# Start of the expert phase: bias load moved into routing, new chunk orders, tensor-engine warm-up and an interleaved prologue

A Trainium2 kernel in raw Bass, reviewed for correctness before it was run.

## The reference

~~~python
import numpy as np
import jax
import jax.numpy as jnp
def _softmax(x, axis=-1):
    return jax.nn.softmax(x, axis=axis)
def _gelu(x):
    return jax.nn.gelu(x, approximate=True)
def _silu(x):
    return jax.nn.silu(x)
def _sigmoid(x):
    return jax.nn.sigmoid(x)
def _layernorm(x, axis=-1, eps=1e-05):
    m = jnp.mean(x, axis=axis, keepdims=True)
    v = jnp.var(x, axis=axis, keepdims=True)
    return (x - m) / jnp.sqrt(v + eps)
def _scatter_add(tgt, idx, src, axis=0):
    return tgt.at[idx].add(src)
def _segment_sum(src, seg, n):
    return jax.ops.segment_sum(src, seg, n)
kernel_name = 'mk_macaron_d1_jaxref_r4_8cde1e'
def setup_inputs(seed: int=0):
    np.random.seed(seed)
    _w = jnp.asarray
    def _L0_attn_setup():
        import jax, jax.numpy as jnp
        import numpy as np
        D_MODEL, D_INNER, D_STATE, D_CONV, DT_RANK = (256, 512, 16, 4, 64)
        B, T = (2, 512)
        def rmsnorm(x):
            eps = jnp.asarray(jnp.finfo(x.dtype).eps, x.dtype)
            return x * jax.lax.rsqrt(jnp.mean(jnp.square(x), axis=-1, keepdims=True) + eps)
        def silu(x):
            return x * jax.nn.sigmoid(x)
        def mamba(xn, in_proj_w, conv_w, conv_b, x_proj_w, dt_proj_w, dt_proj_b, A_log, D, out_proj_w):
            b, t, _ = xn.shape
            xz = jnp.einsum('btd,ed->bte', xn, in_proj_w)
            x_in, z = jnp.split(xz, 2, axis=-1)
            x_pad = jnp.pad(x_in, ((0, 0), (D_CONV - 1, 0), (0, 0)))
            x_conv = sum((conv_w[:, k] * x_pad[:, k:k + t, :] for k in range(D_CONV))) + conv_b
            x_conv = silu(x_conv)
            x_dbl = jnp.einsum('bte,fe->btf', x_conv, x_proj_w)
            dt_low = x_dbl[..., :DT_RANK]
            B_ssm = x_dbl[..., DT_RANK:DT_RANK + D_STATE]
            C_ssm = x_dbl[..., DT_RANK + D_STATE:]
            dt = jax.nn.softplus(jnp.einsum('btr,er->bte', dt_low, dt_proj_w) + dt_proj_b)
            A = -jnp.exp(A_log)
            def step(h, inp):
                dt_t, B_t, C_t, u_t = inp
                dA = jnp.exp(dt_t[..., None] * A)
                h = h * dA + (dt_t * u_t)[..., None] * B_t[:, None, :]
                y = jnp.einsum('bes,bs->be', h, C_t)
                return (h, y)
            tm = lambda a: jnp.swapaxes(a, 0, 1)
            h0 = jnp.zeros((b, D_INNER, D_STATE), xn.dtype)
            _, ys = jax.lax.scan(step, h0, (tm(dt), tm(B_ssm), tm(C_ssm), tm(x_conv)))
            y = tm(ys) + x_conv * D
            y = y * silu(z)
            return jnp.einsum('bte,de->btd', y, out_proj_w)
        key = jax.random.key(seed)
        ks = jax.random.split(key, 12)
        s = 0.02
        A_log = jnp.log(jnp.broadcast_to(jnp.arange(1, D_STATE + 1, dtype=jnp.float32), (D_INNER, D_STATE)))
        return {'x': jax.random.normal(ks[0], (B, T, D_MODEL), jnp.float32), 'in_proj_w': jax.random.normal(ks[1], (2 * D_INNER, D_MODEL), jnp.float32) * s, 'conv_w': jax.random.normal(ks[2], (D_INNER, D_CONV), jnp.float32) * 0.2, 'conv_b': jax.random.normal(ks[3], (D_INNER,), jnp.float32) * s, 'x_proj_w': jax.random.normal(ks[4], (DT_RANK + 2 * D_STATE, D_INNER), jnp.float32) * s, 'dt_proj_w': jax.random.normal(ks[5], (D_INNER, DT_RANK), jnp.float32) * 0.1, 'dt_proj_b': jax.random.normal(ks[6], (D_INNER,), jnp.float32) * 0.1 - 4.0, 'A_log': A_log, 'D': jax.random.normal(ks[7], (D_INNER,), jnp.float32) * s, 'out_proj_w': jax.random.normal(ks[8], (D_MODEL, D_INNER), jnp.float32) * s, 'c_fc_w': jax.random.normal(ks[9], (2 * D_MODEL, D_MODEL), jnp.float32) * s, 'c_proj_w': jax.random.normal(ks[10], (D_MODEL, 2 * D_MODEL), jnp.float32) * s}
    _L0_attn_in = _L0_attn_setup()
    def _L0_ffn_setup():
        import math
        import jax, jax.numpy as jnp
        import numpy as np
        B, L, D, FF, E, K = (4, 512, 256, 1024, 8, 2)
        CAPACITY_FACTOR = 1.25
        T = B * L
        CAP = math.ceil(CAPACITY_FACTOR * T * K / E)
        key = jax.random.key(seed)
        ks = jax.random.split(key, 7)
        return {'h': jax.random.normal(ks[0], (B, L, D), dtype=jnp.float32), 'gate_w': 0.02 * jax.random.normal(ks[1], (E, D), dtype=jnp.float32), 'gate_b': jnp.zeros((E,), dtype=jnp.float32), 'W1': 0.02 * jax.random.normal(ks[2], (E, D, FF), dtype=jnp.float32), 'b1': jnp.zeros((E, FF), dtype=jnp.float32), 'W2': 0.02 * jax.random.normal(ks[3], (E, FF, D), dtype=jnp.float32), 'b2': jnp.zeros((E, D), dtype=jnp.float32)}
    _L0_ffn_in = _L0_ffn_setup()
    _d = {'L0_attn_x': _L0_attn_in['x'], 'L0_attn_in_proj_w': _L0_attn_in['in_proj_w'], 'L0_attn_conv_w': _L0_attn_in['conv_w'], 'L0_attn_conv_b': _L0_attn_in['conv_b'], 'L0_attn_x_proj_w': _L0_attn_in['x_proj_w'], 'L0_attn_dt_proj_w': _L0_attn_in['dt_proj_w'], 'L0_attn_dt_proj_b': _L0_attn_in['dt_proj_b'], 'L0_attn_A_log': _L0_attn_in['A_log'], 'L0_attn_D': _L0_attn_in['D'], 'L0_attn_out_proj_w': _L0_attn_in['out_proj_w'], 'L0_attn_c_fc_w': _L0_attn_in['c_fc_w'], 'L0_attn_c_proj_w': _L0_attn_in['c_proj_w'], 'L0_ffn_gate_w': _L0_ffn_in['gate_w'], 'L0_ffn_gate_b': _L0_ffn_in['gate_b'], 'L0_ffn_W1': _L0_ffn_in['W1'], 'L0_ffn_b1': _L0_ffn_in['b1'], 'L0_ffn_W2': _L0_ffn_in['W2'], 'L0_ffn_b2': _L0_ffn_in['b2']}
    _x0 = _d['L0_attn_x']
    _d['L0_attn_x'] = jax.random.normal(jax.random.fold_in(jax.random.key(seed), 1), (2, 2048, 256), dtype=_x0.dtype)
    del _x0
    return _d
def reference(L0_attn_x, L0_attn_in_proj_w, L0_attn_conv_w, L0_attn_conv_b, L0_attn_x_proj_w, L0_attn_dt_proj_w, L0_attn_dt_proj_b, L0_attn_A_log, L0_attn_D, L0_attn_out_proj_w, L0_attn_c_fc_w, L0_attn_c_proj_w, L0_ffn_gate_w, L0_ffn_gate_b, L0_ffn_W1, L0_ffn_b1, L0_ffn_W2, L0_ffn_b2):
    def _L0_attn_ref(x, in_proj_w, conv_w, conv_b, x_proj_w, dt_proj_w, dt_proj_b, A_log, D, out_proj_w, c_fc_w, c_proj_w):
        import jax, jax.numpy as jnp
        import numpy as np
        D_MODEL, D_INNER, D_STATE, D_CONV, DT_RANK = (256, 512, 16, 4, 64)
        B, T = (2, 512)
        def rmsnorm(x):
            eps = jnp.asarray(jnp.finfo(x.dtype).eps, x.dtype)
            return x * jax.lax.rsqrt(jnp.mean(jnp.square(x), axis=-1, keepdims=True) + eps)
        def silu(x):
            return x * jax.nn.sigmoid(x)
        def mamba(xn, in_proj_w, conv_w, conv_b, x_proj_w, dt_proj_w, dt_proj_b, A_log, D, out_proj_w):
            b, t, _ = xn.shape
            xz = jnp.einsum('btd,ed->bte', xn, in_proj_w)
            x_in, z = jnp.split(xz, 2, axis=-1)
            x_pad = jnp.pad(x_in, ((0, 0), (D_CONV - 1, 0), (0, 0)))
            x_conv = sum((conv_w[:, k] * x_pad[:, k:k + t, :] for k in range(D_CONV))) + conv_b
            x_conv = silu(x_conv)
            x_dbl = jnp.einsum('bte,fe->btf', x_conv, x_proj_w)
            dt_low = x_dbl[..., :DT_RANK]
            B_ssm = x_dbl[..., DT_RANK:DT_RANK + D_STATE]
            C_ssm = x_dbl[..., DT_RANK + D_STATE:]
            dt = jax.nn.softplus(jnp.einsum('btr,er->bte', dt_low, dt_proj_w) + dt_proj_b)
            A = -jnp.exp(A_log)
            def step(h, inp):
                dt_t, B_t, C_t, u_t = inp
                dA = jnp.exp(dt_t[..., None] * A)
                h = h * dA + (dt_t * u_t)[..., None] * B_t[:, None, :]
                y = jnp.einsum('bes,bs->be', h, C_t)
                return (h, y)
            tm = lambda a: jnp.swapaxes(a, 0, 1)
            h0 = jnp.zeros((b, D_INNER, D_STATE), xn.dtype)
            _, ys = jax.lax.scan(step, h0, (tm(dt), tm(B_ssm), tm(C_ssm), tm(x_conv)))
            y = tm(ys) + x_conv * D
            y = y * silu(z)
            return jnp.einsum('bte,de->btd', y, out_proj_w)
        x = x + mamba(rmsnorm(x), in_proj_w, conv_w, conv_b, x_proj_w, dt_proj_w, dt_proj_b, A_log, D, out_proj_w)
        h = rmsnorm(x)
        h = jnp.square(jax.nn.relu(jnp.einsum('btd,ed->bte', h, c_fc_w)))
        x = x + jnp.einsum('bte,de->btd', h, c_proj_w)
        return x
    def _L0_ffn_ref(h, gate_w, gate_b, W1, b1, W2, b2):
        import math
        import jax, jax.numpy as jnp
        import numpy as np
        B, L, D, FF, E, K = (4, 512, 256, 1024, 8, 2)
        CAPACITY_FACTOR = 1.25
        T = B * L
        CAP = math.ceil(CAPACITY_FACTOR * T * K / E)
        Bb, Ll, Dm = h.shape
        Tt = Bb * Ll
        x = h.reshape(Tt, Dm)
        logits = x @ gate_w.T + gate_b
        probs = jax.nn.softmax(logits, axis=-1)
        topk_prob, topk_idx = jax.lax.top_k(probs, K)
        y = jnp.zeros((Tt, Dm), dtype=h.dtype)
        n_slots = E * CAP
        for c in range(K):
            idx = topk_idx[:, c]
            prb = topk_prob[:, c]
            oh = jax.nn.one_hot(idx, E, dtype=jnp.int32)
            pos = jnp.take_along_axis(jnp.cumsum(oh, axis=0) - 1, idx[:, None], axis=1)[:, 0]
            keep = pos < CAP
            buf_idx = jnp.where(keep, idx * CAP + pos, n_slots)
            xbuf = jnp.zeros((n_slots, Dm), x.dtype).at[buf_idx].set(x, mode='drop')
            xb = xbuf.reshape(E, CAP, Dm)
            hmid = jax.nn.relu(jnp.einsum('ecd,edf->ecf', xb, W1) + b1[:, None, :])
            yb = jnp.einsum('ecf,efd->ecd', hmid, W2) + b2[:, None, :]
            ytok = yb.reshape(n_slots, Dm)[jnp.clip(buf_idx, 0, n_slots - 1)]
            y = y + ytok * (prb * keep.astype(prb.dtype))[:, None]
        return y.reshape(Bb, Ll, Dm)
    x = L0_attn_x
    x = x + 0.5 * _L0_ffn_ref(_layernorm(x, axis=-1), L0_ffn_gate_w, L0_ffn_gate_b, L0_ffn_W1, L0_ffn_b1, L0_ffn_W2, L0_ffn_b2)
    x = x + _L0_attn_ref(_layernorm(x, axis=-1), L0_attn_in_proj_w, L0_attn_conv_w, L0_attn_conv_b, L0_attn_x_proj_w, L0_attn_dt_proj_w, L0_attn_dt_proj_b, L0_attn_A_log, L0_attn_D, L0_attn_out_proj_w, L0_attn_c_fc_w, L0_attn_c_proj_w)
    x = x + 0.5 * _L0_ffn_ref(_layernorm(x, axis=-1), L0_ffn_gate_w, L0_ffn_gate_b, L0_ffn_W1, L0_ffn_b1, L0_ffn_W2, L0_ffn_b2)
    return x
_drawn_inputs = setup_inputs
def setup_inputs(seed=0):
    import zlib
    import numpy as np
    out = dict(_drawn_inputs(seed))
    spreads = {'L0_ffn_gate_b': (0.0, 0.1), 'L0_ffn_b1': (0.0, 0.1), 'L0_ffn_b2': (0.0, 0.1)}
    factors = {}
    for name, (base, spread) in spreads.items():
        noise = np.random.default_rng([zlib.crc32(name.encode()), seed]).standard_normal(out[name].shape)
        drawn = base * np.exp(spread * noise) if base else spread * noise
        out[name] = jnp.asarray(drawn.astype(out[name].dtype))
    for name, factor in factors.items():
        out[name] = (out[name] * factor).astype(out[name].dtype)
    return out
~~~

## The kernel before

This version passed the check below.

Parts that the change does not touch are left out, as marked.

~~~python
import math
import concourse.bass as bass
from concourse import mybir
from contextlib import ExitStack
FP32 = mybir.dt.float32
FP32R = mybir.dt.float32r
BF16 = mybir.dt.bfloat16
U32 = mybir.dt.uint32
ALU = mybir.AluOpType
ACT = mybir.ActivationFunctionType
AX = mybir.AxisListType
P = 128
TOKENS, D = 4096, 256
BATCH = 2
TT = TOKENS // P
DK = D // P
EXPERTS, FF, TOPK = 8, 1024, 2
CAP = 640
ROWS_E = TOPK * CAP
BLOCKS = EXPERTS * ROWS_E // P
CH = 256
CPE = ROWS_E // CH
CHT = CH // P
NCHUNK = EXPERTS * CPE
FK = FF // P
FP = FK // 2
DROPPED = 20000
LN_EPS = 1e-5
RMS_EPS = 1.1920928955078125e-07
DI, DS, DC, DR = 512, 16, 4, 64
EK = DI // P
CT = 512
CTT = CT // P
MCH = TOKENS // CT
XPR = DR + 2 * DS
W_IN, W_XP = 0, DK * 2 * DI
W_DT = W_XP + EK * XPR
W_OUT = W_DT + DI
W_FC = W_OUT + EK * D
W_PJ = W_FC + DK * 2 * D
W_ALL = W_PJ + EK * D
C_CW, C_CB, C_DB, C_D, C_AL, C_ALL = 0, 4, 5, 6, 7, 7 + DS
def sem_maker(nc, C, tag):
    def get(name, own=False):
        full = f"{tag}_{name}" if own else f"{tag[0]}_{name}"
        if full not in C["sems"]:
            C["sems"][full] = C["whole"].enter_context(nc.semaphore(full))
        return C["sems"][full]
    return get
def buf_maker(nc, ctx, tag):
    return lambda name, shape, dt=FP32: ctx.enter_context(nc.sbuf_tensor(f"{tag}_{name}", shape, dt))
# ... lines 52 to 58 left out
def choose(V, dve, link, C, B, ts, shifted, exp_ok, calls):
    n = ts.stop - ts.start
    bc = lambda a: a.unsqueeze(2).to_broadcast([P, n, EXPERTS])
    lg, pr, w1, red, sel, top = B["lg"][:, ts, :], B["pr"][:, ts, :], B["w1"][:, ts, :], B["red"][:, :, ts], C["sel"][:, :, ts], C["top"][:, :, ts]
    link(V.tensor_reduce(red[:, 0, :], lg, AX.X, ALU.max))
    V.tensor_tensor(lg, lg, bc(red[:, 0, :]), ALU.subtract).then_inc(shifted, 1)
    dve.wait_ge(exp_ok, calls)
    link(V.tensor_reduce(red[:, 1, :], lg, AX.X, ALU.add))
    link(V.reciprocal(red[:, 1, :], red[:, 1, :]))
    link(V.tensor_tensor(pr, lg, bc(red[:, 1, :]), ALU.mult))
    rank = C["rank"][:, :].unsqueeze(1).to_broadcast([P, n, EXPERTS])
    for c in range(TOPK):
        wc = top[:, c, :]
        link(V.tensor_reduce(wc, pr, AX.X, ALU.max))
        link(V.tensor_tensor(w1, pr, bc(wc), ALU.is_equal))
        link(V.tensor_tensor(w1, w1, rank, ALU.mult))
        link(V.tensor_reduce(sel[:, c, :], w1, AX.X, ALU.max))
        if c == 0:
            link(V.tensor_tensor(w1, w1, bc(sel[:, 0, :]), ALU.is_equal))
            link(V.scalar_tensor_tensor(pr, w1, -2.0, pr, ALU.mult, ALU.add))
def route(nc, tag, X, C, PS, R, raw, W1, W2, xrows, sums, x_dram):
    ctx = ExitStack()
    with ctx:
        sem, sb = sem_maker(nc, C, tag), buf_maker(nc, ctx, tag)
        st = sb("stats", [P, TT, 6])
        small = sb("small", [P, 6, TT])
        mean, rstd, dif, mhalf = small[:, 0, :], small[:, 1, :], small[:, 2, :], small[:, 3, :]
        NX = 4
        xn = sb("xn", [P, NX, CTT, D])
        xnT = sb("xnT", [P, 2, DK, 4 * P])
        lg = sb("lg", [P, TT, EXPERTS])
        pr = sb("pr", [P, TT, EXPERTS])
        w1 = sb("w1", [P, TT, EXPERTS])
        w2 = sb("w2", [P, TT, EXPERTS])
        red = sb("red", [P, 4, TT])
        oh = sb("oh", [P, TOPK, EXPERTS, TT])
# ... lines 95 to 114 left out
        GT, NH = 4, 4
# ... lines 116 to 135 left out
        QUARTERS, HALVES = 4, 2
        Q = TT // QUARTERS
        @block.sync
        def _(sp):
            def store(h):
                for g in range(NX):
                    sp.wait_ge(xn_ok, h * NX + (g + 1))
                    sp.dma_start(xrows[bass.ds(h * (NX * 4 * P) + g * 4 * P, 4 * P), 0:D].rearrange("(t p) d -> p t d", p=P),
                                 xn[:, g, :, :]).then_inc(xn_out[g], 16)
            if x_dram is None:
                sp.wait_ge(xn_ok, 1)
                sp.dma_start(xrows[TOKENS - CT:TOKENS, 0:D].rearrange("(t p) d -> p t d", p=P), xn[:, 0, :, :]).then_inc(xn_out[0], 16)
            else:
                for h in range(HALVES):
# ... lines 150 to 154 left out
                            sp.wait_ge(xn_out[g], h * 16)
                            sp.sem_inc(xn_free, 1)
                    store(h)
                for g in range(NX):
                    sp.wait_ge(xn_out[g], HALVES * 16)
            for q in range(4):
                load_quarter(sp, W1, W2, raw, 0, q).then_inc(sem_maker(nc, C, "e" + tag[1])(f"wraw{q}"), 16)
            for q in range(QUARTERS):
                sp.dma_start(sums[q * Q * P:(q + 1) * Q * P, :].rearrange("(t p) d -> p t d", p=P),
                             X[:, q * Q:(q + 1) * Q, :]).then_inc(based, 16)
            sp.wait_ge(w_ok, 1)
            sp.dma_start(xrows[:, D:D + TOPK].rearrange("(t p) c -> p t c", p=P), halves[:, :, :]).then_inc(w_out, 16)
            sp.wait_ge(based, 16 * QUARTERS)
            sp.wait_ge(w_out, 16)
            if x_dram is None:
                sp.wait_ge(xn_out[0], 16)
        @block.vector
        def _(dve):
            V = nc.vector
            link = chain(dve, dch)
            V.memset(zrow[:, :], 0.0).then_inc(zero_set, 1)
            V.memset(mhalf, -0.5)
            if x_dram is not None:
                V.memset(ones[:, :], 1.0 / D).then_inc(mean_set, 1)
                dve.wait_ge(mean_ok, 1)
                V.tensor_tensor(C["gate"][:, :, :], C["gate"][:, :, :],
                                PS[:, 6, 0:EXPERTS].unsqueeze(1).to_broadcast([P, DK, EXPERTS]), ALU.subtract).then_inc(centred, 1)
            link(V.memset(runs[:, :, :, :], 1.0))
            V.memset(runs[:, :, :, 0], 0.0)
# ... lines 184 to 190 left out
            def statistics(q):
# ... lines 192 to 195 left out
                LINKS = 6
# ... lines 197 to 274 left out
        def _(gp):
            G = nc.gpsimd
# ... lines 277 to 296 left out
        def _(act):
# ... lines 298 to 302 left out
            else:
                for h in range(HALVES):
                    for pair in range(0, NX, 2):
                        for g in range(2):
                            act.wait_ge(tp_ok, h * NX + (pair + g + 1 + TP0))
                            nc.scalar.activation(xnT[:, g, :, :], PS[:, 2 * g:2 * g + 2, :], ACT.Copy).then_inc(xnT_ok, 1)
                        for g in range(2):
                            act.wait_ge(lgp_ok, h * NX + (pair + g + 1))
                            nc.scalar.activation(lg[:, bass.ds(h * (NX * 4) + (pair + g) * 4, 4), :],
                                                 PS[:, 4 + g, 0:4 * EXPERTS].rearrange("p (t e) -> p t e", e=EXPERTS),
# ... lines 313 to 327 left out
        def _(pe):
# ... lines 329 to 335 left out
            for h in range(HALVES if x_dram is not None else 0):
                for pair in range(0, NX, 2):
                    for g in range(2):
                        pe.wait_ge(x_in[(h * NX + pair + g) // 2], 16)
                        for k in range(DK):
                            for a in range(4):
# ... lines 342 to 344 left out
                    for g in range(2):
                        pe.wait_ge(xnT_ok, h * NX + (pair + g + 1))
                        if h + pair + g == 0:
                            pe.wait_ge(centred, 1)
                        pe.wait_ge(lg_ok, h * NX + (pair + g + 1))
                        for a in range(4):
                            for k in range(DK):
# ... lines 352 to 356 left out
            ohf = ohb[:, :, :, :].rearrange("p c e t -> p (c e t)")
            nc.tensor.matmul(PS[:, 0, :], C["upper"][:, :], ohf, start=True, stop=True)
            nc.tensor.matmul(PS[:, 1, :], C["onesb"][:, :], ohf, start=True, stop=True).then_inc(cum_ok, 1)
            pe.sem_inc(hot_used, HU0)
            pe.wait_ge(zero_set, 1)
            both, second = PS[:, 2, 0:2 * BLOCKS], PS[:, 2, 2 * BLOCKS:3 * BLOCKS]
            edge = lambda **flags: nc.tensor.matmul(PS[:, 2, 0:3 * BLOCKS], zrow[:, 0:P], zrow[:, 0:3 * BLOCKS], **flags)
            edge(start=True, stop=False)
            for i in range(TT // (NH * GT)):
                for g in range(NH):
# ... lines 367 to 369 left out
                        for c in range(TOPK):
                            if c == 1:
                                nc.tensor.matmul(second, inlow[:, g, a, c, :], hot[:, g, a, c, :], start=False, stop=False)
                            last = nc.tensor.matmul(both, inlow[:, g, a, c, :], inblock[:, g, a, c, :, :].rearrange("p n s -> p (n s)"),
                                                    start=False, stop=False)
                    last.then_inc(hot_used, 1)
            edge(start=False, stop=True).then_inc(tab_ok, 1)
def load_quarter(sp, W1, W2, raw, e, q):
    if q < 2:
        return sp.dma_start(raw[:, q, :], W1[bass.ds(e, 1), q * P:(q + 1) * P, :].rearrange("o p f -> p (o f)"))
    src = W2[bass.ds(e, 1), (q - 2) * 4 * P:(q - 1) * 4 * P, :].rearrange("o (j p) d -> p (o j) d", p=P)
    return sp.dma_start(raw[:, q, :].rearrange("p (j d) -> p j d", d=D), src)
def experts(nc, tag, C, PS, R, raw, xrows, sums, W1, W2, b2):
    ctx = ExitStack()
    with ctx:
        sem, sb = sem_maker(nc, C, tag), buf_maker(nc, ctx, tag)
        wh = sb("wh", [P, 2, 4, FF], FP32R)
        wl = sb("wl", [P, 2, 4, FF], FP32R)
        xin = sb("xin", [P, CPE, CHT, D + TOPK])
        both_w = sb("both_w", [P, CHT, TOPK])
        wv = sb("wv", [P, CPE, CHT])
        xh = sb("xh", [P, 2, DK, CH], FP32R)
        xl = sb("xl", [P, 2, DK, CH], FP32R)
        u = sb("u", [P, FP, 2, CH])
        hh = sb("hh", [P, 2, FK, CH], FP32R)
        hl = sb("hl", [P, 2, FK, CH], FP32R)
        ysb = sb("ysb", [P, CPE, CHT, D])
        gix = sb("gix", [P, 2, CPE * CHT], U32)
        six = sb("six", [P, 2, CPE * CHT], U32)
        b2_all = sb("b2", [P, EXPERTS, D])
        b2_in = sem("b2_in")
        wraw = [sem(f"wraw{q}") for q in range(4)]
        wh_ok, wl_ok = sem("wh_ok"), sem("wl_ok")
        xin_ok = [sem(f"xin{b}", own=True) for b in range(CPE)]
        gx_ok, sx_ok, carried = sem("gx_ok"), sem("sx_ok"), sem("carried")
        xT_ok, xh_ok, xl_ok = sem("xT_ok"), sem("xh_ok"), sem("xl_ok")
        s1_ok, u_ok, hh_ok, hl_ok = sem("s1_ok"), sem("u_ok"), sem("hh_ok"), sem("hl_ok")
        y_ok, yb_ok, yw_ok, passed = sem("y_ok"), sem("yb_ok"), sem("yw_ok"), sem("passed")
        part_w, picked = sem("part_w"), sem("picked")
        stored, ysb_free = [sem(f"stored{b}", own=True) for b in range(CPE)], sem("ysb_free")
        block = ctx.enter_context(nc.Block())
        B_XT, B_S1, B_Y = 0, 1, 5
        TURN = 2 * CPE
        Y0, YB0, YF0 = 1, 2, CPE
        BEHIND = 3
        LANDED = 16 * CHT
        LEAD = 2
        SPARSE_FIRST = (4, 3, 2, 0, 1)
        def part(i, c):
            return c if (i, c // CPE) == (0, 0) else SPARSE_FIRST[c % CPE]
        def next_rows(eng, i, c, known):
            e = 2 * i + c // CPE
            if e not in known:
                known[e] = rows_of(eng, i, c // CPE)
            if c % CPE == CPE - 1 and e + 1 < EXPERTS:
                known[e + 1] = rows_of(eng, (e + 1) // 2, (e + 1) % 2)
        def chunks(eng, step):
            for i in range(EXPERTS // 2 - 1):
                for c in range(TURN):
                    step(i, c, False)
            for c in range(TURN):
                step(EXPERTS // 2 - 1, c, True)
        def rows_of(eng, i, e2):
            return eng.value_load(R["rows"][0:1, bass.ds(i * 2 + e2, 1)], min_val=0, max_val=ROWS_E)
# ... lines 434 to 436 left out
                return work()
            eng.sem_inc(passed, 1)
            with eng.If(known[2 * i + c // CPE] > j * CH):
                work()
            with eng.Else():
                for s, so_far, n in signal:
                    eng.wait_ge(s, so_far)
                    eng.sem_inc(s, n)
        @block.sync
        def _(sp):
            def load_w(e, q):
                load_quarter(sp, W1, W2, raw, e, q).then_inc(wraw[q], 16)
            sp.dma_start(b2_all[:, :, :].rearrange("p e d -> p (e d)"), b2.to_broadcast([P, EXPERTS * D])).then_inc(b2_in, 16)
            def step(i, c, last):
                e2, j = divmod(c, CPE)
                if j < 4 and not (last and e2 == 1):
                    sp.wait_ge(wl_ok, i * 8 + (4 * e2 + j + 1))
                    load_w(i * 2 + (e2 + 1), j)
            chunks(sp, step)
        @block.gpsimd
        def _(gp):
            G = nc.gpsimd
            last_token = gp.to_reg(TOKENS - 1)
            def indices(i, c, buffer, table, done):
                e = c // CPE
# ... lines 462 to 467 left out
            def gather(i, c):
                if c % CPE == 0:
                    indices(i, c, gix, "token", gx_ok)
                for t in range(CHT):
                    G.indirect_dma_start(out=xin[:, c % CPE, t, :], out_offset=None, in_=xrows, in_offset=column(gix, i, c, t),
                                         bounds_check=last_token, oob_is_err=False).then_inc(xin_ok[c % CPE], 16)
            def scatter(i, c):
                for t in range(CHT):
                    G.indirect_dma_start(out=sums, out_offset=column(six, i, c, t), in_=ysb[:, c % CPE, t, :], in_offset=None,
                                         compute_op=ALU.add, bounds_check=last_token, oob_is_err=False).then_inc(stored[c % CPE], 16)
            def settled(i, c):
                gp.wait_ge(stored[c % CPE], i * (2 * LANDED) + LANDED * (c // CPE + 1))
                gp.sem_inc(ysb_free, 1)
            def step(i, c, first=False, last=False):
                for ahead in range(LEAD + 1) if first and c == 0 else (LEAD,):
                    read = c + ahead
# ... lines 484 to 502 left out
            for c in range(BEHIND, TURN):
                step(EXPERTS // 2 - 1, c, last=True)
            for b in range(CPE):
                gp.wait_ge(stored[b], LANDED * EXPERTS)
        @block.tensor
        def _(pe):
            M = nc.tensor.matmul
            pe.sem_inc(y_ok, Y0)
            def turn(i, c, first=False):
                pe.wait_ge(xin_ok[c % CPE], i * (2 * LANDED) + LANDED * (c // CPE + 1))
                if not first:
                    pe.wait_ge(xl_ok, i * TURN + c)
                for k in range(DK):
                    for t in range(CHT):
                        last = nc.tensor.transpose(PS[:, B_XT, k * CH + t * P:k * CH + (t + 1) * P],
                                                   xin[:, c % CPE, t, k * P:(k + 1) * P], C["ident"][:, :])
                last.then_inc(xT_ok, 1)
            rows = {}
            def up(i, c, first=False):
                e2, j = divmod(c, CPE)
                w = e2 % 2
                if j == 0:
                    pe.wait_ge(wl_ok, i * 8 + (4 * e2 + 2))
                pe.wait_ge(xl_ok, i * TURN + (c + 1))
                if_taken(pe, rows, i, c, lambda: up_products(i, c, w, first), [(s1_ok, i * (TURN * FP) + c * FP, FP)])
            def up_products(i, c, w, first):
                for pair in range(FP):
                    if not first:
                        pe.wait_ge(u_ok, i * (TURN * FP) + ((c - 1) * FP + pair + 1))
                    for m in range(2):
                        f = slice((2 * pair + m) * P, (2 * pair + m + 1) * P)
                        terms = [(wx[:, w, k, f], rx[:, c % 2, k, :]) for k in range(DK)
                                 for wx, rx in ((wh, xh), (wh, xl), (wl, xh))]
                        for n, (a, r) in enumerate(terms):
                            last = M(PS[:, B_S1 + pair, m * CH:(m + 1) * CH], a, r, start=(n == 0), stop=(n == len(terms) - 1))
                    last.then_inc(s1_ok, 1)
            def down(i, c):
                e2, j = divmod(c, CPE)
                w = e2 % 2
                if j == 0:
                    pe.wait_ge(wl_ok, i * 8 + (4 * e2 + 4))
                pe.wait_ge(hl_ok, i * (TURN * FP) + (c + 1) * FP)
                pe.wait_ge(yb_ok, i * TURN + (c - 1 + YB0))
                if_taken(pe, rows, i, c, lambda: down_products(c, w), [(y_ok, i * TURN + (c + Y0), 1)])
            def down_products(c, w):
                for t in range(CHT):
                    ts = slice(t * P, (t + 1) * P)
                    terms = [(hx[:, c % 2, f, ts], wx[:, w, 2 + f // 4, (f % 4) * D:(f % 4 + 1) * D])
                             for f in range(FK) for hx, wx in ((hh, wh), (hl, wh), (hh, wl))]
                    for n, (a, r) in enumerate(terms):
                        last = M(PS[:, B_Y + c % 2, t * D:(t + 1) * D], a, r, start=(n == 0), stop=(n == len(terms) - 1))
                last.then_inc(y_ok, 1)
            turn(0, 0, first=True)
            turn(0, 1)
            up(0, 0, first=True)
            def step(i, c, last):
                next_rows(pe, i, c, rows)
                if not (last and c + 2 >= TURN):
                    turn(*((i, c + 2) if c + 2 < TURN else (i + 1, c + 2 - TURN)))
                if not (last and c + 1 >= TURN):
                    up(*((i, c + 1) if c + 1 < TURN else (i + 1, c + 1 - TURN)))
                down(i, c)
            chunks(pe, step)
        @block.scalar
        def _(act):
            A = nc.scalar.activation
            def split_w(e2, i, q):
                act.wait_ge(wraw[q], i * 32 + 16 * (e2 + 1))
                A(wh[:, e2 % 2, q, :], raw[:, q, :], ACT.Copy).then_inc(wh_ok, 1)
            def rows(i, c):
                act.wait_ge(xT_ok, i * TURN + (c + 1))
                A(xh[:, c % 2, :, :].rearrange("p k c -> p (k c)"), PS[:, B_XT, :], ACT.Copy).then_inc(xh_ok, 1)
            taken = {}
            def hidden(i, c):
                if_taken(act, taken, i, c, lambda: high(i, c), [(hh_ok, i * (TURN * FP) + c * FP, FP)])
            def high(i, c):
                for pair in range(FP):
                    act.wait_ge(u_ok, i * (TURN * FP) + (c * FP + pair + 1))
                    A(hh[:, c % 2, 2 * pair:2 * pair + 2, :], u[:, pair, :, :], ACT.Relu).then_inc(hh_ok, 1)
            for q in range(4):
                split_w(0, 0, q)
            rows(0, 0)
            rows(0, 1)
            hidden(0, 0)
            def step(i, c, last):
                e2, j = divmod(c, CPE)
                next_rows(act, i, c, taken)
                if not (last and c + 2 >= TURN):
                    act.wait_ge(s1_ok, i * (TURN * FP) + (c + 1) * FP)
                    rows(*((i, c + 2) if c + 2 < TURN else (i + 1, c + 2 - TURN)))
                act.wait_ge(y_ok, i * TURN + (c + Y0))
                if not (last and c + 1 >= TURN):
                    hidden(*((i, c + 1) if c + 1 < TURN else (i + 1, c + 1 - TURN)))
                if j >= 1 and not (last and e2 == 1):
                    split_w(*((1, i) if e2 == 0 else (0, i + 1)), j - 1)
            chunks(act, step)
        @block.vector
        def _(dve):
            V = nc.vector
            dve.sem_inc(yb_ok, YB0)
            dve.sem_inc(ysb_free, YF0)
            def split_w(e2, i, q):
                dve.wait_ge(wh_ok, i * 8 + (4 * e2 + q + 1))
                V.tensor_tensor(wl[:, e2 % 2, q, :], raw[:, q, :], wh[:, e2 % 2, q, :].bitcast(FP32), ALU.subtract).then_inc(wl_ok, 1)
            def rows(i, c):
                dve.wait_ge(xh_ok, i * TURN + (c + 1))
# ... lines 609 to 617 left out
            def hidden(i, c):
                if_taken(dve, taken, i, c, lambda: bias_and_low(i, c),
                         [(u_ok, i * (TURN * FP) + c * FP, FP), (hl_ok, i * (TURN * FP) + c * FP, FP)])
            def bias_and_low(i, c):
                e2 = c // CPE
                def bias(pair):
                    dve.wait_ge(s1_ok, i * (TURN * FP) + (c * FP + pair + 1))
                    b1 = C["b1"][:, bass.ds(i * (2 * FK) + (e2 * FK + 2 * pair), 2)]
                    V.tensor_tensor(u[:, pair, :, :], PS[:, B_S1 + pair, :].rearrange("p (m c) -> p m c", m=2),
                                    b1.unsqueeze(2).to_broadcast([P, 2, CH]), ALU.add).then_inc(u_ok, 1)
                def low(pair):
                    dve.wait_ge(hh_ok, i * (TURN * FP) + (c * FP + pair + 1))
                    V.scalar_tensor_tensor(hl[:, c % 2, 2 * pair:2 * pair + 2, :], u[:, pair, :, :], 0.0,
                                           hh[:, c % 2, 2 * pair:2 * pair + 2, :].bitcast(FP32), ALU.max, ALU.subtract).then_inc(hl_ok, 1)
                bias(0)
                for pair in range(1, FP):
                    bias(pair)
                    low(pair - 1)
                low(FP - 1)
            def out(i, c):
                e2 = c // CPE
                dve.wait_ge(y_ok, i * TURN + (c + 1 + Y0))
                dve.wait_ge(ysb_free, i * TURN + (c + 1))
                b2 = b2_all[:, bass.ds(i * 2 + e2, 1), :].rearrange("p o d -> p (o d)")
                V.tensor_tensor(ysb[:, c % CPE, :, :], PS[:, B_Y + c % 2, :].rearrange("p (t d) -> p t d", t=CHT),
                                b2.unsqueeze(1).to_broadcast([P, CHT, D]), ALU.add).then_inc(yb_ok, 1)
                dve.wait_ge(yb_ok, i * TURN + (c + 1 + YB0))
                for t in range(CHT):
                    y = ysb[:, c % CPE, t, :]
                    last = V.tensor_scalar(y, y, wv[:, c % CPE, t:t + 1], None, ALU.mult)
                last.then_inc(yw_ok, 1)
            for q in range(4):
                split_w(0, 0, q)
            rows(0, 0)
            rows(0, 1)
            hidden(0, 0)
            dve.wait_ge(b2_in, 16)
            def step(i, c, last):
                e2, j = divmod(c, CPE)
                next_rows(dve, i, c, taken)
                if not (last and c + 2 >= TURN):
                    dve.wait_ge(s1_ok, i * (TURN * FP) + (c + 1) * FP)
                    rows(*((i, c + 2) if c + 2 < TURN else (i + 1, c + 2 - TURN)))
                dve.wait_ge(y_ok, i * TURN + (c + Y0))
                if not (last and c + 1 >= TURN):
                    hidden(*((i, c + 1) if c + 1 < TURN else (i + 1, c + 1 - TURN)))
                out(i, c)
                if j >= 1 and not (last and e2 == 1):
                    split_w(*((1, i) if e2 == 0 else (0, i + 1)), j - 1)
            chunks(dve, step)
def mamba(nc, X, C, PS, sums, mamba_w, mamba_c, bc_dram, xrows):
    ctx = ExitStack()
    with ctx:
        sem, sb = sem_maker(nc, C, "m"), buf_maker(nc, ctx, "m")
        MW = sb("MW", [P, W_ALL])
        mc = sb("mc", [P, EK, C_ALL])
        A = sb("A", [P, EK, DS])
# ... lines 675 to 684 left out
        XI = sb("XI", [P, EK, DC - 1 + CT])
        U = sb("U", [P, 2, EK, CT])
        TH = sb("TH", [P, 6, CT])
# ... lines 688 to 693 left out
        XR = sb("XR", [P, CTT, D])
        XP = sb("XP", [P, CTT, D])
        ssq = sb("ssq", [P, CTT])
        SZ = sb("SZ", [P, 2, CTT, DI])
        YT = sb("YT", [P, 2, CT])
        DT = sb("DT", [P, EK, CT])
        DTU = sb("DTU", [P, EK, CT])
        NDB = 3
        dB = sb("dB", [P, NDB, 2, CT])
        NG = 4
        G = sb("G", [P, NG, 2, CT])
        HS = sb("HS", [P, 2, CT])
        ST = sb("ST", [P, DS, EK])
        NBC = 4
        BC = sb("BC", [P, NBC, 2, CT])
        sp1 = (XR[:, :, :].rearrange("p (j h) d -> p j (h d)", j=2), hT[:, :, :])
        XD = sb("XD", [P, CT])
        w_in, mc_in, dch, a_raw, a_ok, diag_ok = (sem(n) for n in ("w_in", "mc_in", "dch", "a_raw", "a_ok", "diag_ok"))
        var_ok, pow_ok, stat_ok, w_in2 = (sem(n) for n in ("var_ok", "pow_ok", "stat_ok", "w_in2"))
        CALLS = [(0, 1), (1, 1)] + [(n, 2) for n in range(2, MCH, 2)]
# ... lines 714 to 733 left out
        ROW_HOME = [(U, 0), (U, 1), (DTU, None), (DT, None)]
# ... lines 735 to 741 left out
        ROWS_AT = {
# ... lines 743 to 749 left out
        R_T, R_L = {6: 2, 7: 4}, {5: 6, 6: 7, 7: 2}
        GROUPS = [slice(0, 4 * CTT), slice(4 * CTT, 7 * CTT), slice(7 * CTT, TT)]
        CHOSEN = [slice(0, 7 * CTT), slice(7 * CTT, TT)]
        block = ctx.enter_context(nc.Block())
        B_H, B_Y, AHEAD = 2, 6, 2
        PAIRS = EK // 2
        STEPS = PAIRS * DS
        def on_pool(n, j):
            return j == 1 and n % 2 == 1 and n % DS < DS - 1
        SHARED = STEPS // 2 - PAIRS
        LAG = 2
# ... lines 761 to 774 left out
        ON_PE, ON_ACT, ON_DVE, ON_POOL = range(4)
        _ = None
        LATE = {
# ... lines 778 to 781 left out
        EARLY = {
# ... lines 783 to 788 left out
        BACK = {
# ... lines 790 to 795 left out
        RING = sorted((use for table in (LATE, EARLY, BACK) for use in table if table[use][ON_PE] is not None),
                      key=lambda use: [table[use][ON_PE] for table in (LATE, EARLY, BACK) if use in table][0])
        BANK = {use: n % 2 for n, use in enumerate(RING)}
        def uses(turn, bank):
            late, early, back = turn not in ("end",), turn not in ("end",), turn in ("mid", "last", "end")
            return [use for use in RING if BANK[use] == bank and (
# ... lines 802 to 811 left out
        F_FIRST, FIRST_BANK = {}, {}
# ... lines 813 to 817 left out
        ON_VECTOR = [("c", 2), ("c", 3)]
        FIRST = [("xr", 0)] + [use for use in F_FIRST if use[0] in "Tx"] + ON_VECTOR + [("c", 0), ("c", 1)] + [
# ... lines 820 to 844 left out
        SEND_AT, GATES_AT = 26, 28
        def run(eng, turn, front, back, last_yz, between=lambda p: None):
            for p in FIRST:
                front(p, 0, 0)
# ... lines 849 to 874 left out
        def _(sp):
            def load_sums(call):
                n, chunks = CALLS[call]
                sp.dma_start(X[:, n * CTT:(n + chunks) * CTT, :],
                             sums[n * CT:(n + chunks) * CT, :].rearrange("(t p) d -> p t d", p=P)).then_inc(landed[call], 16)
            load_sums(0)
            sp.dma_start(mc[:, :, :], mamba_c).then_inc(mc_in, 16)
# ... lines 882 to 886 left out
            def load(at, j):
# ... lines 888 to 897 left out
                src = bc_dram[k:k + 1, j, n % DS:n % DS + 1, :].rearrange("o q t -> (o q) t")
                sp.dma_start(BC[:, at % NBC, j, :], src.to_broadcast([P, CT])).then_inc((c_in if j else b_in)[at % NBC], 16)
            def send(k):
                wait_read(sp, k, ("xp", 0))
                sp.dma_start(bc_dram[bass.ds(k, 1), :, :, :].rearrange("o j s t -> (o j s) t"),
                             XD[DR:XPR, :]).then_inc(bc_out, 16)
            def front(p, k, par):
                if p == ("xp", 0):
                    send(k)
            def turn(k, par, has_front, has_back):
                sp.wait_ge(bc_out, k * 16 + 16)
                for p in range(PAIRS):
# ... lines 910 to 927 left out
        def _(pe):
            M = nc.tensor.matmul
# ... lines 930 to 1035 left out
            def between(p):
# ... lines 1037 to 1040 left out
                elif p == ("hT", 0):
# ... lines 1042 to 1044 left out
                    logits(6, PS[:, R_L[6], :]).then_inc(r_l, 1)
            def turn(k, par, has_front, has_back):
                for p in range(PAIRS):
                    for s in range(DS):
# ... lines 1049 to 1087 left out
        def _(act):
# ... lines 1089 to 1216 left out
            def rows(p):
# ... lines 1218 to 1225 left out
                else:
                    F(r_turned(c)[:, d, :], bank(p, MCH), ACT.Copy).then_inc(read(p, MCH), 1)
            def turn(k, par, has_front, has_back):
                if is_first(k):
                    for s in range(AHEAD):
# ... lines 1231 to 1257 left out
        def _(gp):
            G_ = nc.gpsimd
# ... lines 1260 to 1303 left out
            def weigh(k, n):
# ... lines 1305 to 1308 left out
                G_.tensor_tensor(G[:, n % NG, 1, :], HS[:, on_pool_before(n) % 2, :], BC[:, n % NBC, 1, :], ALU.mult).then_inc(p_ok, 1)
            def turn(k, par, has_front, has_back):
                for p in range(PAIRS):
                    es = slice(2 * p, 2 * p + 2)
# ... lines 1313 to 1335 left out
        def _(dve):
            V = nc.vector
# ... lines 1338 to 1350 left out
            LINKS = 10
# ... lines 1352 to 1406 left out
            def gated(k, p, par):
# ... lines 1408 to 1414 left out
                V.tensor_tensor(YT[:, :, :].rearrange(apart, d=P), PS[:, B_Y:B_Y + 2, :].rearrange(apart, d=P),
                                SZ[:, par, :, 2 * p * P:(2 * p + 2) * P].rearrange("p a (j d) -> p j a d", d=P), ALU.mult).then_inc(yz_ok, 1)
            def turn(k, par, has_front, has_back):
                for p in range(PAIRS):
                    for s in range(DS):
# ... lines 1420 to 1443 left out
                        V.tensor_tensor(ST[:, s, 2 * p:2 * p + last].bitcast(U32), PS[:, at:at + last, CT - 1].bitcast(U32),
                                        mask[:, bass.ds(k + 1, 1)].to_broadcast([P, last]), ALU.bitwise_and).then_inc(kept, 1)
                        if not on_pool(n, 1):
                            weigh(1)
# ... lines 1448 to 1450 left out
            R_LINKS = 6
# ... lines 1452 to 1469 left out
            def normal_rows(c):
# ... lines 1471 to 1474 left out
                last.then_inc(r_xn, 1)
            def scaled(out, raw, ts):
                factors = C["late"][:, 0, :] if ts.start >= 7 * CTT else r_rstd[:, ts]
                return V.tensor_tensor(out, raw, factors.unsqueeze(2).to_broadcast([P, ts.stop - ts.start, EXPERTS]), ALU.mult)
# ... lines 1479 to 1512 left out
def build(nc, x, gate, gate_b, b1, b2, w1, w2, mamba_w, mamba_c, out):
    ctx = ExitStack()
    with ctx:
        keep = buf_maker(nc, ctx, "keep")
        X = keep("X", [P, TT, D])
        C = {
            "whole": ctx, "sems": {},
            "ident": keep("ident", [P, P]), "upper": keep("upper", [P, P], BF16), "onesb": keep("onesb", [P, P], BF16),
            "gate": keep("gate", [P, DK, EXPERTS]), "gb": keep("gb", [P, EXPERTS]), "rank": keep("rank", [P, EXPERTS]),
            "region": keep("region", [P, EXPERTS]), "b1": keep("b1", [P, EXPERTS * FK]),
# ... lines 1523 to 1525 left out
        PS = ctx.enter_context(nc.psum_tensor("PS", [P, 8, 512], FP32))
        xrows = nc.dram_tensor("xrows", (TOKENS, D + TOPK), FP32, kind="Internal").ap()
        sums = nc.dram_tensor("sums", (TOKENS, D), FP32, kind="Internal").ap()
        setup(nc, C, gate, gate_b, b1, X, x)
        tokens_to_experts(nc, "0", X, C, PS, xrows, sums, w1, w2, b2, x)
        bc_dram = nc.dram_tensor("bc_rows", (MCH, 2, DS, CT), FP32, kind="Internal").ap()
        mamba(nc, X, C, PS, sums, mamba_w, mamba_c, bc_dram, xrows)
        clear(nc, C, ("r", "e"))
        tokens_to_experts(nc, "1", X, C, PS, xrows, out, w1, w2, b2, None)
def tokens_to_experts(nc, n, X, C, PS, xrows, sums, w1, w2, b2, x_dram):
    ctx = ExitStack()
    with ctx:
        sb = buf_maker(nc, ctx, f"layer{n}")
        R = dict(token=sb("token", [P, BLOCKS], U32), dest=sb("dest", [P, BLOCKS], U32),
                 rows=sb("rows", [P, EXPERTS], U32), pick=sb("pick", [P, BLOCKS, TOPK]))
        raw = sb("raw", [P, 4, FF])
        route(nc, "r" + n, X, C, PS, R, raw, w1, w2, xrows, sums, x_dram)
        experts(nc, "e" + n, C, PS, R, raw, xrows, sums, w1, w2, b2)
def clear(nc, C, tags):
    numbers = sorted(h.num for name, h in C["sems"].items() if name.split("_")[0] in tags)
    with nc.Block() as block:
        @block.gpsimd
        def _(gp):
            start = 0
            for n in range(1, len(numbers) + 1):
                if n == len(numbers) or numbers[n] != numbers[n - 1] + 1:
                    gp.sem_clear(range(numbers[start], numbers[n - 1] + 1))
                    start = n
def setup(nc, C, gate, gate_b, b1, X, x):
    ctx = ExitStack()
    with ctx:
        sem = sem_maker(nc, C, "s")
        loaded, made = sem("loaded"), sem("made")
        ints = ctx.enter_context(nc.sbuf_tensor("ints", [P, 2, EXPERTS], mybir.dt.int32))
        block = ctx.enter_context(nc.Block())
        @block.sync
        def _(sp):
            sp.dma_start(C["gate"][:, :, :], gate).then_inc(loaded, 16)
            sp.dma_start(C["gb"][:, :], gate_b.to_broadcast([P, EXPERTS])).then_inc(loaded, 16)
            sp.dma_start(C["b1"][:, :], b1).then_inc(loaded, 16)
            for q in range(4):
                rows = TOKENS // 4
                sp.dma_start(X[:, q * (TT // 4):(q + 1) * (TT // 4), :],
                             x[q * rows:(q + 1) * rows, :].rearrange("(t p) d -> p t d", p=P)).then_inc(sem_maker(nc, C, "r0")(f"x_in{q}"), 16)
            sp.wait_ge(loaded, 48)
        @block.gpsimd
        def _(gp):
            G = nc.gpsimd
# ... lines 1574 to 1585 left out
def kernel(**inputs):
# ... lines 1587 to 1616 left out
    for name, a in arrays.items():
        feed[name] = np.ascontiguousarray(a)
        args.append(nc.dram_tensor(name, a.shape, _mybir.dt.from_np(a.dtype), kind="ExternalInput").ap())
    args.append(nc.dram_tensor("out", (TOKENS, D), _mybir.dt.float32, kind="ExternalOutput").ap())
# ... lines 1621 to 1624 left out
~~~

## The change

The change shortens the start of each expert phase. The bias broadcast is issued during routing. The next expert's weight loads are held back until the first five gathers have landed, and forty small matmuls run while the first gather is in flight. The first expert's weight split is cut in two, so that chunk 0 can start its up-projection once the W1 half is ready, with chunk 1's transposes placed in the middle of it. New chunk orders alternate dense and sparse parts, so that skipped chunks fall between full ones.

~~~diff
--- before.py
+++ after.py
@@ -75,9 +75,9 @@
         link(V.tensor_reduce(sel[:, c, :], w1, AX.X, ALU.max))
         if c == 0:
             link(V.tensor_tensor(w1, w1, bc(sel[:, 0, :]), ALU.is_equal))
             link(V.scalar_tensor_tensor(pr, w1, -2.0, pr, ALU.mult, ALU.add))
-def route(nc, tag, X, C, PS, R, raw, W1, W2, xrows, sums, x_dram):
+def route(nc, tag, X, C, PS, R, raw, b2_all, W1, W2, b2, xrows, sums, x_dram):
     ctx = ExitStack()
     with ctx:
         sem, sb = sem_maker(nc, C, tag), buf_maker(nc, ctx, tag)
         st = sb("stats", [P, TT, 6])
@@ -163,8 +163,10 @@
                 sp.dma_start(sums[q * Q * P:(q + 1) * Q * P, :].rearrange("(t p) d -> p t d", p=P),
                              X[:, q * Q:(q + 1) * Q, :]).then_inc(based, 16)
             sp.wait_ge(w_ok, 1)
             sp.dma_start(xrows[:, D:D + TOPK].rearrange("(t p) c -> p t c", p=P), halves[:, :, :]).then_inc(w_out, 16)
+            sp.dma_start(b2_all[:, :, :].rearrange("p e d -> p (e d)"),
+                         b2.to_broadcast([P, EXPERTS * D])).then_inc(sem_maker(nc, C, "e" + tag[1])("b2_in"), 16)
             sp.wait_ge(based, 16 * QUARTERS)
             sp.wait_ge(w_out, 16)
             if x_dram is None:
                 sp.wait_ge(xn_out[0], 16)
@@ -378,9 +380,9 @@
     if q < 2:
         return sp.dma_start(raw[:, q, :], W1[bass.ds(e, 1), q * P:(q + 1) * P, :].rearrange("o p f -> p (o f)"))
     src = W2[bass.ds(e, 1), (q - 2) * 4 * P:(q - 1) * 4 * P, :].rearrange("o (j p) d -> p (o j) d", p=P)
     return sp.dma_start(raw[:, q, :].rearrange("p (j d) -> p j d", d=D), src)
-def experts(nc, tag, C, PS, R, raw, xrows, sums, W1, W2, b2):
+def experts(nc, tag, C, PS, R, raw, b2_all, xrows, sums, W1, W2):
     ctx = ExitStack()
     with ctx:
         sem, sb = sem_maker(nc, C, tag), buf_maker(nc, ctx, tag)
         wh = sb("wh", [P, 2, 4, FF], FP32R)
@@ -395,9 +397,8 @@
         hl = sb("hl", [P, 2, FK, CH], FP32R)
         ysb = sb("ysb", [P, CPE, CHT, D])
         gix = sb("gix", [P, 2, CPE * CHT], U32)
         six = sb("six", [P, 2, CPE * CHT], U32)
-        b2_all = sb("b2", [P, EXPERTS, D])
         b2_in = sem("b2_in")
         wraw = [sem(f"wraw{q}") for q in range(4)]
         wh_ok, wl_ok = sem("wh_ok"), sem("wl_ok")
         xin_ok = [sem(f"xin{b}", own=True) for b in range(CPE)]
@@ -412,12 +413,13 @@
         TURN = 2 * CPE
         Y0, YB0, YF0 = 1, 2, CPE
         BEHIND = 3
         LANDED = 16 * CHT
+        WARM = 40
         LEAD = 2
-        SPARSE_FIRST = (4, 3, 2, 0, 1)
+        FIRST_ORDER, ORDER = (0, 3, 1, 4, 2), (3, 0, 4, 2, 1)
         def part(i, c):
-            return c if (i, c // CPE) == (0, 0) else SPARSE_FIRST[c % CPE]
+            return (FIRST_ORDER if (i, c // CPE) == (0, 0) else ORDER)[c % CPE]
         def next_rows(eng, i, c, known):
             e = 2 * i + c // CPE
             if e not in known:
                 known[e] = rows_of(eng, i, c // CPE)
@@ -445,9 +447,10 @@
         @block.sync
         def _(sp):
             def load_w(e, q):
                 load_quarter(sp, W1, W2, raw, e, q).then_inc(wraw[q], 16)
-            sp.dma_start(b2_all[:, :, :].rearrange("p e d -> p (e d)"), b2.to_broadcast([P, EXPERTS * D])).then_inc(b2_in, 16)
+            for b in range(CPE):
+                sp.wait_ge(xin_ok[b], LANDED)
             def step(i, c, last):
                 e2, j = divmod(c, CPE)
                 if j < 4 and not (last and e2 == 1):
                     sp.wait_ge(wl_ok, i * 8 + (4 * e2 + j + 1))
@@ -526,8 +529,10 @@
                 pe.wait_ge(xl_ok, i * TURN + (c + 1))
                 if_taken(pe, rows, i, c, lambda: up_products(i, c, w, first), [(s1_ok, i * (TURN * FP) + c * FP, FP)])
             def up_products(i, c, w, first):
                 for pair in range(FP):
+                    if first and pair == FP // 2:
+                        turn(0, 1)
                     if not first:
                         pe.wait_ge(u_ok, i * (TURN * FP) + ((c - 1) * FP + pair + 1))
                     for m in range(2):
                         f = slice((2 * pair + m) * P, (2 * pair + m + 1) * P)
@@ -551,10 +556,12 @@
                              for f in range(FK) for hx, wx in ((hh, wh), (hl, wh), (hh, wl))]
                     for n, (a, r) in enumerate(terms):
                         last = M(PS[:, B_Y + c % 2, t * D:(t + 1) * D], a, r, start=(n == 0), stop=(n == len(terms) - 1))
                 last.then_inc(y_ok, 1)
+            pe.wait_ge(gx_ok, 1)
+            for _ in range(WARM):
+                M(PS[:, B_Y + 1, 0:P], C["onesb"][:, :], C["upper"][:, :], start=True, stop=True)
             turn(0, 0, first=True)
-            turn(0, 1)
             up(0, 0, first=True)
             def step(i, c, last):
                 next_rows(pe, i, c, rows)
                 if not (last and c + 2 >= TURN):
@@ -578,11 +585,13 @@
             def high(i, c):
                 for pair in range(FP):
                     act.wait_ge(u_ok, i * (TURN * FP) + (c * FP + pair + 1))
                     A(hh[:, c % 2, 2 * pair:2 * pair + 2, :], u[:, pair, :, :], ACT.Relu).then_inc(hh_ok, 1)
-            for q in range(4):
+            for q in range(2):
                 split_w(0, 0, q)
             rows(0, 0)
+            for q in range(2, 4):
+                split_w(0, 0, q)
             rows(0, 1)
             hidden(0, 0)
             def step(i, c, last):
                 e2, j = divmod(c, CPE)
@@ -645,11 +654,13 @@
                 for t in range(CHT):
                     y = ysb[:, c % CPE, t, :]
                     last = V.tensor_scalar(y, y, wv[:, c % CPE, t:t + 1], None, ALU.mult)
                 last.then_inc(yw_ok, 1)
-            for q in range(4):
+            for q in range(2):
                 split_w(0, 0, q)
             rows(0, 0)
+            for q in range(2, 4):
+                split_w(0, 0, q)
             rows(0, 1)
             hidden(0, 0)
             dve.wait_ge(b2_in, 16)
             def step(i, c, last):
@@ -1538,10 +1549,11 @@
         sb = buf_maker(nc, ctx, f"layer{n}")
         R = dict(token=sb("token", [P, BLOCKS], U32), dest=sb("dest", [P, BLOCKS], U32),
                  rows=sb("rows", [P, EXPERTS], U32), pick=sb("pick", [P, BLOCKS, TOPK]))
         raw = sb("raw", [P, 4, FF])
-        route(nc, "r" + n, X, C, PS, R, raw, w1, w2, xrows, sums, x_dram)
-        experts(nc, "e" + n, C, PS, R, raw, xrows, sums, w1, w2, b2)
+        b2_all = sb("b2", [P, EXPERTS, D])
+        route(nc, "r" + n, X, C, PS, R, raw, b2_all, w1, w2, b2, xrows, sums, x_dram)
+        experts(nc, "e" + n, C, PS, R, raw, b2_all, xrows, sums, w1, w2)
 def clear(nc, C, tags):
     numbers = sorted(h.num for name, h in C["sems"].items() if name.split("_")[0] in tags)
     with nc.Block() as block:
         @block.gpsimd
~~~

## The check

The check is the build for the chip, then a run in the instruction-level simulator with its race detector on. The run must end, and the outputs must be finite and agree with the reference within bounds. The ways it can end:

A. it passes
B. a data race: two accesses to the same memory (SBUF, PSUM or DRAM) that nothing orders, a PSUM bank conflict among them
C. a semaphore race: a wait that different increments can meet, or an increment or clear that is not ordered with a wait and can change what the wait sees
D. deadlock or hang: instructions wait on each other for ever, whether the build finds the cycle, the simulator stops, or the run times out
E. NaN or inf turns up in an output or on the way
F. wrong values: finite, but they differ from the reference by more than the check allows
G. a read of memory that was never written or still holds another tile's data, or an access out of bounds
H. the build refuses the kernel: no space, an operand or instruction that the hardware rules do not allow, or a check of the builder such as low-precision accumulation
I. the chip stops the program with an error

## The review, before the run

**Bias buffer.** `b2_all` now lives in `tokens_to_experts`, outside both inner contexts, so no route or expert buffer can overlap it. Both places resolve to the semaphore `e_b2_in`. The load adds 16 and `dve.wait_ge(b2_in, 16)` precedes the first `out`. `clear` zeroes the `e_` names between layers. The expert-phase footprint is unchanged. Routing grows by 8 KiB per partition, and its visible buffers are far smaller than those of the expert phase. The new signatures match their calls.

**Prologue order.**
- PE: `turn(0,0)`; `up(0,0)` needs `wl_ok >= 2` and `xl_ok >= 1`; pairs 0 and 1; `turn(0,1)`; pairs 2 and 3.
- ACT and DVE: split quarters 0 and 1, rows 0, split quarters 2 and 3, rows 1, then hidden 0.
- DVE has raised `wl_ok` to 2 and `xl_ok` to 1 before it needs anything from chunk 1.
- Rows 1 needs `xT_ok >= 2`, which PE gives after pair 1. With `first` set, no pair waits on `u_ok`. There is no cycle.
- `turn(0,1)` rewrites bank 0 behind `xl_ok >= 1`, after ACT and DVE have read it. The open sums are in banks 1 to 4, and each group closes before the transposes.

**Sync waits.** `xin_ok[b] >= 32` needs both 16-count gathers of chunks 0 to 4.
- ACT blocks in step 1 on `wraw[0] >= 32`, which needs the SP load and therefore gather 4.
- The gpsimd step is partly hidden. If it scatters chunk c after gathering c+2, gather 4 follows scatter 1, which needs `out(0,1)`.
- DVE runs `out(0,1)` before its own `split_w(1,0,0)`. It needs only `down(0,1)` and expert 0's weights, which routing loaded. ACT finishes `hidden(0,2)` before it blocks. No cycle closes.
- `xin_ok` is per layer (`own=True`). The second gather into a buffer cannot complete the first 32 counts, because the buffer must be consumed first.

**Warm-up.** The matmuls use bf16 constants and write bank 6, columns 0 to 127. Bank 6's next writer is `down`, on the same in-order engine. DVE's first read of it is behind `y_ok >= 3`, which follows the end of `down(0,0)`. `gx_ok >= 1` is raised by the first index copy, and the next copy belongs to a chunk whose buffer PE must first have read.

**Chunk order.** Both tuples are permutations of 0 to 4. `part` is the single visible mapping, and the hidden index and pick code presumably uses it. Part 0 stays first for expert 0, whose `up(0,0)` and `hidden(0,0)` run before `next_rows` fills `known`. From step 0 the count is loaded before chunk 1 needs it. The `Else` branches wait for the running count and add the same amount, so scattered skips keep every total. The parities of `hh`, `hl`, `xh` and `xl` are guarded by `y_ok` and `s1_ok` even over a skip.

**Least trusted place.** `out` is not conditional. It reads all 512 columns of `PS[:, B_Y + c % 2, :]` even when `down` was skipped.
- In the old order, expert 0's chunks 0 and 1 were parts 0 and 1, so banks 5 and 6 were filled before any likely skip.
- Now chunk 1 is part 3, skipped when expert 0 has at most 768 rows.
- In layer 0, bank 6 has visibly held only columns 0 to 7 from routing, and 0 to 127 from the warm-up. Columns 128 to 511 would then be read as NaN into `ysb`.
- Such rows are presumably dropped by the scatter's bounds check, so the output would survive, but NaN would appear on the way.
- The mean load is 4096·2/8 = 1024 rows. A gate bias of 0.1 against a logit spread of about 0.32 must pull expert 0 a quarter below the mean. That is roughly a one in five event for one expert. Layer 1 is safe if mamba fills bank 6, its `B_Y`.

**Numerics.** Only the order of the scatter additions changes.

Chances: A 0.70, B 0.05, C 0.04, D 0.06, E 0.08, F 0.02, G 0.03, H 0.02, I 0.00.

Forecast: A

## The result

The version read memory that it had not written, or went out of bounds.

~~~text
RuntimeError: Attempt to read data for psum tensor PS (id: 1) accessed memory that's partially uninitialized
~~~

## The repair

A later version passed the same check. Against the failing version:

~~~diff
--- before.py
+++ after.py
@@ -410,19 +410,19 @@
         stored, ysb_free = [sem(f"stored{b}", own=True) for b in range(CPE)], sem("ysb_free")
         block = ctx.enter_context(nc.Block())
         B_XT, B_S1, B_Y = 0, 1, 5
         TURN = 2 * CPE
         Y0, YB0, YF0 = 1, 2, CPE
         BEHIND = 3
         LANDED = 16 * CHT
         WARM = 40
         LEAD = 2
-        FIRST_ORDER, ORDER = (0, 3, 1, 4, 2), (3, 0, 4, 2, 1)
+        FIRST_ORDER, ORDER = (0, 1, 3, 2, 4), (3, 0, 4, 2, 1)
         def part(i, c):
             return (FIRST_ORDER if (i, c // CPE) == (0, 0) else ORDER)[c % CPE]
         def next_rows(eng, i, c, known):
             e = 2 * i + c // CPE
             if e not in known:
                 known[e] = rows_of(eng, i, c // CPE)
             if c % CPE == CPE - 1 and e + 1 < EXPERTS:
                 known[e + 1] = rows_of(eng, (e + 1) // 2, (e + 1) % 2)
         def chunks(eng, step):
~~~

## Why

**The fault.** In layer 0 the vector engine reads a PSUM bank most of which nothing had written. Four places combine.

- `FIRST_ORDER, ORDER = (0, 3, 1, 4, 2), (3, 0, 4, 2, 1)` makes chunk 1 of expert 0 part 3.
- `with eng.If(known[2 * i + c // CPE] > j * CH):` then runs `down(0, 1)` only when expert 0 has more than 3 · 256 = 768 rows. Here `j` is taken to be the part; the line that sets it is among those left out.
- The `Else` branch keeps the semaphore count without the work: `eng.wait_ge(s, so_far)` and `eng.sem_inc(s, n)`.
- `out` is not under `if_taken`. It always reads all 512 columns of `PS[:, B_Y + c % 2, :]`.

**Order of events, with expert 0 at 768 rows or fewer.**
1. `pe.sem_inc(y_ok, Y0)` sets `y_ok` to 1.
2. The warm-up writes `PS[:, B_Y + 1, 0:P]`, which is bank 6, columns 0 to 127.
3. `down(0, 0)` is part 0. It fills bank 5 and raises `y_ok` to 2.
4. `down(0, 1)` is skipped. The `Else` branch waits for 2 and adds 1, so `y_ok` is 3.
5. On the vector engine `out(0, 1)` waits for `i * TURN + (c + 1 + Y0)`, which is 3. The wait passes and the read covers bank 6, columns 0 to 511.

In the printed code nothing has written columns 128 to 511 of bank 6 by then. Routing's printed use of that bank is `PS[:, 6, 0:EXPERTS]`, eight columns. The tool therefore reports the tensor as "partially uninitialized" and stops at the read.

The synchronisation is sound in itself. The semaphore says that the chunk has been dealt with, and the reader treats that as saying that the bank holds data.

**Why the earlier version passed.** `return c if (i, c // CPE) == (0, 0) else SPARSE_FIRST[c % CPE]` kept parts 0 and 1 first for expert 0. `if_taken` never skips parts 0 and 1, so `down(0, 1)` had always filled bank 6 before `out(0, 1)`.

**The repair.** It changes one tuple, to `(0, 1, 3, 2, 4)`. Chunk 1 becomes part 1 again, which `if_taken` never skips, so `down(0, 1)` always runs, and it writes both 256-column halves of bank 6. A later skipped chunk then reads old but written sums. The bias load, the warm-up, the waits in `block.sync` and the interleaved prologue are all unchanged in the passing version, so they are not at fault.

This removes the fault but leaves its pattern. `out` still reads PSUM after a skipped `down`. A cure that does not rest on chunk 1's place in the order would write all 512 columns of bank 6 before the first chunk, for example with the warm-up spread over four column slices (not run).

**Not settled.** The message names neither the instruction nor the bank, and expert 0's count is not printed. If this explanation holds, the failure implies that it is at most 768. Other PSUM readers fit less well: `rows` follows unconditional transposes, `bias` is skipped together with its products, and bank 5 is filled by part 0 under both orders.

## On a chip

Probably no harm: the PSUM page of the Trainium skill says that nothing resets PSUM data within a process and names no error for reading what was never written, so a chip would most likely raise no fault here and read zeros or an earlier kernel's leftovers. These would go through `ysb` to a scatter with `bounds_check=last_token, oob_is_err=False`. That the unused rows carry out-of-range indices rests on the constant `DROPPED = 20000` and on code left out, so it is likely but not shown.

## The review in hindsight

The review named the cause under "Least trusted place": the unconditional `out`, chunk 1 as part 3, the 768-row threshold, bank 6 and columns 128 to 511. It still forecast A.

Two steps went wrong. "Columns 128 to 511 would then be read as NaN into `ysb`" took the failure to be a value travelling on, so the larger share went to E (0.08) and G got 0.03. The message shows that this simulator refuses the read itself, whether or not the scatter drops the rows.

The other step is what was done with "roughly a one in five event for one expert". The review's own chances for E and G add up to only 0.11, so the estimate was not carried into the forecast. The count was not a matter of luck either: `setup_inputs` draws everything from one seed, 0 by default, and for a given seed the reference's routing gives expert 0's rows without running the kernel.

The old `part` was the stronger clue. It made an exception for `(0, 0)` that kept parts 0 and 1 first, and the review saw that this had filled banks 5 and 6 early. The change kept part 0 first but no longer part 1, and put no other full write of bank 6 in its place.

The checks of the bias buffer, the prologue order, the sync waits and the warm-up's ordering agree with the repaired run, which kept all of them.

## What to carry to other kernels

When work can be skipped and its semaphores are made up in the other branch, a passed wait no longer shows that the buffer was written. For every unconditional reader, find the first writer of each buffer and the condition under which that writer runs. A reordering of skippable parts changes that condition, so work it out again with the real threshold for each alternating bank, and count partial writes by column. A read whose result is thrown away later still fails where the checker follows written memory.
